# Two-layer graph network with degree-normalised and mean neighbour aggregation

A Trainium2 kernel in raw Bass, and a series of changes to it. Each change is traced through the code, then its result is given.

The kernel normalises the node rows, writes them to a DRAM table as fp16 high and low halves, and counts the edges per node with one-hot matmuls into `misc`. For each of two layers GpSimd gathers source rows into `ring`, the scalar engine builds one-hot selections in `sel`, and the tensor engine sums them per destination tile in `aggp`. A tile's sum is evacuated by the vector engine, transposed through `trp`, and projected into `outp` or `misc` by tile parity. `turn_weights` and `copy_weights` run once inside the first phase: they transpose the second layer's weights, fold beta into two bias rows and scale the weights by gamma. Every engine runs its own program, and only the named semaphores order one engine against another.

## The inputs

The reference program's inputs, by name, type and shape:

~~~text
x: float32 [6250, 512]
src: int32 [100000]
dst: int32 [100000]
L0_gnn_W: float32 [512, 512]
L0_gnn_b: float32 [512]
L1_gnn_ln_gamma: float32 [512]
L1_gnn_ln_beta: float32 [512]
L1_gnn_w_l: float32 [512, 512]
L1_gnn_b_l: float32 [512]
L1_gnn_w_r: float32 [512, 512]
~~~

## The kernel

This version passes the check below.

~~~python
from contextlib import ExitStack
import concourse.bass as bass
from concourse import mybir
ALU = mybir.AluOpType
ACT = mybir.ActivationFunctionType
F32 = mybir.dt.float32
F16 = mybir.dt.float16
I32 = mybir.dt.int32
U32 = mybir.dt.uint32
P = 128
QUAD = 4
RING = 16
RQ = RING // QUAD
SQ = 8
EPS = 1e-5
UP = 2048.0
HIST_COLS = 40
X_GROUP = 7
def ds(start, size):
    return bass.ds(start, size)
def gnn_kernel(nc, x, src, dst, W0, b0, gamma, beta, w_l, b_l, w_r, out):
    N, D = x.shape
    E = src.shape[0]
    KC = D // P
    NT = (N + P - 1) // P
    LAST = N - (NT - 1) * P
    NB = (E + P - 1) // P
    FULLB = E // P
    BC = (NB + P - 1) // P
    NQ = (NB + QUAD - 1) // QUAD
    STEPS = NQ + NT - 1
    GROUPS = (NB + RING - 1) // RING
    HP = 125
    HC = E // HP
    CHUNKS = HC // HIST_COLS
    XG = NT // X_GROUP
    DIG = NT + P
    assert HP * HC == E and CHUNKS * HIST_COLS == HC and XG * X_GROUP == NT and D == 512
    table = [nc.dram_tensor(f"table{n}", [NT * P, 2 * D], F16, kind="Internal").ap() for n in range(2)]
    xT_dram = nc.dram_tensor("xT_dram", [NT * P, D], F32, kind="Internal").ap()
    with ExitStack() as ctx:
        def sb(name, shape, dt):
            return ctx.enter_context(nc.sbuf_tensor(name, shape, dt))
        def bank(name):
            return ctx.enter_context(nc.psum_tensor(name, [P, 512], F32))
        def sem(name):
            return ctx.enter_context(nc.semaphore(name))
        nodes = sb("nodes", [P, NT * D], F32)
        nodes16 = nodes[:, :].bitcast(F16)
        ring = sb("ring", [P, RING * 2 * D], F16)
        sel = sb("sel", [P, SQ * QUAD * P], F16)
        weights = sb("weights", [P, 3 * KC * D], F32)
        w0_sb, wl_sb, wr_sb = (weights[:, n * KC * D:(n + 1) * KC * D] for n in range(3))
        b0_sb = sb("b0_sb", [P, D], F32)
        Bl = sb("Bl", [P, D], F32)
        Br = sb("Br", [P, D], F32)
        work = sb("work", [P, 13 * D], F32)
        def wk(n):
            return work[:, n * D:(n + 1) * D]
        agg = work[:, 0:2 * D]
        aggT, act_sum, x1, g1, zs = wk(2), wk(3), wk(4), wk(5), wk(6)
        zT = work[:, 7 * D:9 * D]
        beta_b = act_sum
        stage = work[:, 9 * D:11 * D].bitcast(F16)
        res = work[:, 9 * D:11 * D]
        xin = work[:, 11 * D:13 * D]
        t32 = work[:, 0:4 * D]
        dstT = sb("dstT", [P, NQ * QUAD], F32)
        srcT = sb("srcT", [P, NQ * QUAD], U32)
        idx = sb("idx", [P, 2 * RING], U32)
        iotaf = sb("iotaf", [P, P], F32)
        tile0 = sb("tile0", [P, NT], F32)
        thr = sb("thr", [P, 1], F32)
        ident = sb("ident", [P, P], F32)
        ident16 = sb("ident16", [P, P], F16)
        zero16 = sb("zero16", [P, 2], F16)
        iota_t = sb("iota_t", [P, P], F32)
        absd = sb("absd", [P, 2 * QUAD * P], F16)
        eps = sb("eps", [P, 1], F32)
        one_c = sb("one_c", [P, 1], F32)
        gcol = sb("gcol", [P, KC], F32)
        bcol = sb("bcol", [P, KC], F32)
        cnt = sb("cnt", [P, NT], F32)
        cols = sb("cols", [P, 12, NT], F32)
        deg, sdeg, dinv, sdx, rstd0, scale0, bias0, dinv_up, cinv_up, has, sum0, ssq0 = (cols[:, n, :] for n in range(12))
        be_c = sb("be_c", [P, 1], F32)
        be_i = sb("be_i", [1, NT + 1], I32)
        st = sb("st", [P, 12], F32)
        mv = sb("mv", [P, 4], F32)
        rs = sb("rs", [P, 12], F32)
        natd = sel[:, 0:2 * BC * P].bitcast(I32)
        nats = sel[:, 2 * BC * P:4 * BC * P].bitcast(I32)
        natf = weights[:, 0:2 * BC * P]
        d125 = work[:, 0:HC].bitcast(I32)
        dig_i = work[:, HC:3 * HC].bitcast(I32)
        dig = work[:, 3 * HC:4 * HC].bitcast(F16)
        iotax = weights[:, KC * D:KC * D + DIG * HIST_COLS // 2].bitcast(F16)
        onehot = ring[:, :]
        OH = DIG * HIST_COLS
        hcnt = work[0:NT, 12 * D:12 * D + P]
        onesf = work[:, 12 * D + P:12 * D + 2 * P]
        last_lane = work[:, 12 * D + 2 * P:12 * D + 3 * P]
        wnat = work[:, 4 * D:12 * D]
        nmean0 = bias0
        aggp = ctx.enter_context(nc.psum_tensor("aggp", [P, 2 * 512], F32))
        trp, outp, ztp, misc, misc2 = (bank(n) for n in ("trp", "outp", "ztp", "misc", "misc2"))
        outs = (outp, misc)
        ld_d125, ld_nat, ld_w, ld_small = (sem(n) for n in ("ld_d125", "ld_nat", "ld_w", "ld_small"))
        ld_x = [sem(f"ld_x{g}") for g in range(XG)]
        consts, natz, nat_cast, nat_tr, nat_cp = (sem(n) for n in ("consts", "natz", "nat_cast", "nat_tr", "nat_cp"))
        digits, oh_made, oh_used, hist = (sem(n) for n in ("digits", "oh_made", "oh_used", "hist"))
        dchain, cnt_ok, deg_ok, sdeg_ok, mean_ok, var_ok, sdx_ok, scale_ok = (
            sem(n) for n in ("dchain", "cnt_ok", "deg_ok", "sdeg_ok", "mean_ok", "var_ok", "sdx_ok", "scale_ok"))
        bcast, be_ok, be_row, meta = (sem(n) for n in ("bcast", "be_ok", "be_row", "meta"))
        t_made, hi_made, split0, t1_stored = (sem(n) for n in ("t_made", "hi_made", "split0", "t1_stored"))
        wl_ld, w_tr, w_cp, beta_made, bias_mm, w_done = (
            sem(n) for n in ("wl_ld", "w_tr", "w_cp", "beta_made", "bias_mm", "w_done"))
        got = [[sem(f"got{l}_{j}") for j in range(RING)] for l in range(2)]
        def two(name):
            return [sem(f"{name}{l}") for l in range(2)]
        idx_set, idx_read = two("idx_set"), two("idx_read")
        arrived, freed, s_free, s_ready, s_abs, s_iota = (
            two(n) for n in ("arrived", "freed", "s_free", "s_ready", "s_abs", "s_iota"))
        agg_done, agg_out, agg_tr, aggT_ok, mm_done, mm_read, tin_ld, tin_used, res_ok = (
            two(n) for n in ("agg_done", "agg_out", "agg_tr", "aggT_ok", "mm_done", "mm_read", "tin_ld", "tin_used", "res_ok"))
        v1_ok, sd1_ok, v2_ok, sd2_ok, z_ok, z_tr, zT_ok, split_ok, t2_stored, zT_stored = (
            sem(n) for n in ("v1_ok", "sd1_ok", "v2_ok", "sd2_ok", "z_ok", "z_tr", "zT_ok", "split_ok", "t2_stored", "zT_stored"))
        out_stored = sem("out_stored")
        passed, passed_v = sem("passed"), sem("passed_v")
        vchain = sem("vchain")
        block = ctx.enter_context(nc.Block())
        def by_fours(eng, body):
            assert NT % 4 == 1
            for T in range(4):
                slot[0] = T
                body(T)
            with eng.Fori(1, NT // 4) as four:
                for q in range(4):
                    slot[0] = q
                    body(four * 4 + q)
            slot[0] = 0
            body(NT - 1)
        slot = [0]
        def t32_of(T):
            return t32[:, slot[0] * D:(slot[0] + 1) * D]
        @block.sync
        def _(sp):
            sp.dma_start(d125[0:HP, :], dst.rearrange("(p c) -> p c", p=HP)).then_inc(ld_d125, 16)
            sp.wait_ge(natz, 2)
            whole = (BC - 1) * P
            for nat, e in ((natd, dst), (nats, src)):
                sp.dma_start(nat[:, 0:whole].rearrange("p (c l) -> p c l", l=P),
                             e[0:whole * P].rearrange("(c p l) -> p c l", p=P, l=P)).then_inc(ld_nat, 16)
                sp.dma_start(nat[0:FULLB - whole, whole:whole + P],
                             e[whole * P:FULLB * P].rearrange("(p l) -> p l", l=P)).then_inc(ld_nat, 16)
                sp.dma_start(nat[FULLB - whole:NB - whole, whole:whole + E - FULLB * P],
                             e[FULLB * P:E].rearrange("(p l) -> p l", p=1)).then_inc(ld_nat, 16)
            sp.dma_start(b0_sb[:, :], b0.rearrange("(a d) -> a d", a=1).broadcast_to((P, D))).then_inc(ld_small, 16)
            sp.dma_start(Br[:, :], b_l.rearrange("(a d) -> a d", a=1).broadcast_to((P, D))).then_inc(ld_small, 16)
            with nc.allow_non_contiguous_dma("512 numbers, once"):
                sp.dma_start(gcol[:, :], gamma.rearrange("(c p) -> p c", p=P)).then_inc(ld_small, 16)
                sp.dma_start(bcol[:, :], beta.rearrange("(c p) -> p c", p=P)).then_inc(ld_small, 16)
            for g in range(XG):
                t0 = g * X_GROUP
                n = X_GROUP if g < XG - 1 else X_GROUP - 1
                sp.dma_start(nodes[:, t0 * D:(t0 + n) * D].rearrange("p (t d) -> p t d", d=D),
                             x[t0 * P:(t0 + n) * P, :].rearrange("(t p) d -> p t d", p=P)).then_inc(ld_x[g], 16)
                if g == XG - 1:
                    sp.wait_ge(consts, 1)
                    sp.dma_start(nodes[0:LAST, (NT - 1) * D:NT * D], x[(NT - 1) * P:N, :]).then_inc(ld_x[g], 16)
            sp.wait_ge(hist, 1)
            sp.dma_start(w0_sb[:, :].rearrange("p (c n) -> p c n", n=D),
                         W0.rearrange("(c p) n -> p c n", p=P)).then_inc(ld_w, 16)
            for n, w in enumerate((w_l, w_r)):
                sp.dma_start(wnat[:, n * KC * D:(n + 1) * KC * D].rearrange("p (c n) -> p c n", n=D),
                             w.rearrange("(c p) n -> p c n", p=P)).then_inc(wl_ld, 16)
            for g in range(XG):
                sp.wait_ge(split0, X_GROUP * (g + 1))
                t0 = g * X_GROUP
                sp.dma_start(table[0][t0 * P:(t0 + X_GROUP) * P, :].rearrange("(t p) c -> p t c", p=P),
                             nodes16[:, t0 * 2 * D:(t0 + X_GROUP) * 2 * D].rearrange("p (t c) -> p t c", c=2 * D)
                             ).then_inc(t1_stored, 16)
            for l in range(2):
                with sp.Fori(0, GROUPS) as g:
                    for j in range(RING):
                        sp.wait_ge(got[l][j], g * 16 + 16)
                        if j % QUAD == QUAD - 1:
                            sp.sem_inc(arrived[l], 1)
        @block.gpsimd
        def _(pool):
            pool.memset(natd, -1).then_inc(natz, 1)
            pool.memset(nats, 0).then_inc(natz, 1)
            pool.iota(iotax[:, 0:NT * HIST_COLS], [[1, NT], [0, HIST_COLS]], base=0, channel_multiplier=0,
                      allow_small_or_imprecise_dtypes=True).then_inc(digits, 1)
            pool.iota(iotax[:, NT * HIST_COLS:], [[1, P], [0, HIST_COLS]], base=0, channel_multiplier=0,
                      allow_small_or_imprecise_dtypes=True).then_inc(digits, 1)
            pool.memset(nodes[:, (NT - 1) * D:NT * D], 0.0).then_inc(consts, 1)
            for t, v in ((ident, 0.0), (ident16, 0.0), (zero16, 0.0), (onesf, 1.0), (last_lane, 1.0), (eps, EPS), (one_c, 1.0)):
                pool.memset(t[:, :], v).then_inc(consts, 1)
            pool.iota(iotaf[:, :], [[1, P]], base=0, channel_multiplier=0,
                      allow_small_or_imprecise_dtypes=True).then_inc(consts, 1)
            pool.iota(tile0[:, :], [[P, NT]], base=0, channel_multiplier=0,
                      allow_small_or_imprecise_dtypes=True).then_inc(consts, 1)
            pool.iota(thr[:, :], [[0, 1]], base=P, channel_multiplier=P,
                      allow_small_or_imprecise_dtypes=True).then_inc(consts, 1)
            pool.wait_ge(consts, 11)
            for m in (ident, ident16):
                pool.affine_select(out=m[:, :], in_=m[:, :], compare_op=ALU.not_equal, fill=1.0,
                                   base=0, pattern=[[-1, P]], channel_multiplier=1).then_inc(consts, 1)
            pool.affine_select(out=last_lane[:, :], in_=last_lane[:, :], compare_op=ALU.is_ge, fill=0.0,
                               base=-(P - 1), pattern=[[0, P]], channel_multiplier=1).then_inc(consts, 1)
            def high(T):
                pool.wait_ge(t_made, T + 1)
                pool.tensor_copy(nodes16[:, ds(T * 2 * D, D)], t32_of(T)).then_inc(hi_made, 1)
            by_fours(pool, high)
            for l in range(2):
                if l == 0:
                    pool.wait_ge(t1_stored, 16 * XG)
                    pool.wait_ge(meta, 2)
                else:
                    pool.wait_ge(t2_stored, 16 * NT)
                    pool.wait_ge(arrived[0], NQ)
                    pool.wait_ge(s_free[0], STEPS + SQ)
                pool.sem_inc(freed[l], RQ)
                def gather_round(g, q):
                    for j in range(RING):
                        if j % QUAD == 0:
                            pool.wait_ge(freed[l], g * RQ + (j // QUAD + 1))
                            pool.sem_inc(passed, 1)
                        if j == 0:
                            pool.tensor_copy(idx[:, q * RING:(q + 1) * RING], srcT[:, ds(g * RING, RING)]).then_inc(idx_set[l], 1)
                            pool.wait_ge(idx_set[l], g + 1)
                            pool.sem_inc(passed, 1)
                        c = q * RING + j
                        pool.indirect_dma_start(
                            out=ring[:, j * 2 * D:(j + 1) * 2 * D], out_offset=None, in_=table[l],
                            in_offset=bass.IndirectOffsetOnAxis(ap=idx[:, c:c + 1], axis=0)).then_inc(got[l][j], 16)
                assert GROUPS % 2 == 1
                with pool.Fori(0, GROUPS - 1, 2) as g:
                    gather_round(g, 0)
                    gather_round(g + 1, 1)
                gather_round(GROUPS - 1, 0)
        def live(T, back, count=NT):
            return not isinstance(T, int) or 0 <= T - back < count
        def tiles(eng, body, first, drain):
            for T in range(first):
                body(T, T % 2)
            assert NT % 2 == 1 and first % 2 == 0
            with eng.Fori(first, NT - 1, 2) as T:
                body(T, 0)
                body(T + 1, 1)
            for T in range(NT - 1, NT + drain):
                body(T, T % 2)
        @block.scalar
        def _(act):
            act.wait_ge(ld_nat, 96)
            nc.scalar.activation(natf[:, 0:BC * P], natd, ACT.Copy).then_inc(nat_cast, 1)
            nc.scalar.activation(natf[:, BC * P:2 * BC * P], nats, ACT.Copy).then_inc(nat_cast, 1)
            for k in range(2 * BC):
                bk = (trp, ztp)[k % 2]
                act.wait_ge(nat_tr, k + 1)
                to = dstT if k < BC else srcT
                b = (k % BC) * P
                n = min(P, NQ * QUAD - b)
                nc.scalar.activation(to[:, b:b + n], bk[:, 0:n], ACT.Copy).then_inc(nat_cp, 1)
            act.wait_ge(consts, 14)
            passes = [0]
            def summed(T, func, into, **more):
                unused = passes[0] % 2 * 512
                if passes[0] >= 2:
                    act.wait_ge(var_ok, passes[0] - 1)
                passes[0] += 1
                nc.scalar.activation(aggp[:, unused:unused + D], nodes[:, T * D:(T + 1) * D], func,
                                     accum_out=into[:, T:T + 1], **more).then_inc(var_ok, 1)
            for g in range(XG):
                act.wait_ge(ld_x[g], 32 if g == XG - 1 else 16)
                t0 = g * X_GROUP
                for T in range(t0, t0 + X_GROUP):
                    summed(T, ACT.Copy, sum0)
                act.wait_ge(var_ok, passes[0])
                nc.scalar.activation(nmean0[:, t0:t0 + X_GROUP], sum0[:, t0:t0 + X_GROUP], ACT.Copy,
                                     scale=-1.0 / D).then_inc(mean_ok, 1)
                act.wait_ge(mean_ok, g + 1)
                for T in range(t0, t0 + X_GROUP):
                    summed(T, ACT.Square, ssq0, bias=nmean0[:, T:T + 1])
            act.wait_ge(var_ok, 2 * NT)
            nc.scalar.activation(sdx, ssq0, ACT.Sqrt, bias=eps[:, :], scale=1.0 / D).then_inc(sdx_ok, 1)
            act.wait_ge(deg_ok, 1)
            nc.scalar.activation(sdeg, deg, ACT.Sqrt).then_inc(sdeg_ok, 1)
            act.wait_ge(scale_ok, 1)
            def scaled(T):
                if live(T, 4):
                    act.wait_ge(split0, T - 3)
                nc.scalar.activation(t32_of(T), nodes[:, ds(T * D, D)], ACT.Relu,
                                     bias=bias0[:, ds(T, 1)], scale=scale0[:, ds(T, 1)]).then_inc(t_made, 1)
            by_fours(act, scaled)
            def selection(l, T):
                lo = act.value_load(be_i[0:1, ds(T, 1)], min_val=0, max_val=NQ - 1)
                hi = act.value_load(be_i[0:1, ds(T + 1, 1)], min_val=0, max_val=NQ - 1)
                nc.scalar.activation(iota_t[:, :], iotaf[:, :], ACT.Identity, bias=tile0[:, ds(T, 1)]).then_inc(s_iota[l], 1)
                act.wait_ge(s_iota[l], T + 1)
                with act.Fori(lo, hi + 1) as qd:
                    act.wait_ge(s_free[l], qd + T + 1)
                    o = ((qd + T) & 1) * (QUAD * P)
                    for j in range(QUAD):
                        ins = nc.scalar.activation(absd[:, ds(o + j * P, P)], iota_t[:, :], ACT.Abs,
                                                   bias=dstT[:, ds(qd * QUAD + j, 1)], scale=-1.0)
                    ins.then_inc(s_abs[l], 1)
                    act.wait_ge(s_abs[l], qd + T + 1)
                    nc.scalar.activation(sel[:, ds(((qd + T) & (SQ - 1)) * (QUAD * P), QUAD * P)],
                                         absd[:, ds(o, QUAD * P)], ACT.Relu,
                                         bias=one_c[:, :], scale=-1.0).then_inc(s_ready[l], 1)
            def load_x(T, q):
                if live(T, 2):
                    act.wait_ge(tin_used[0], T - 1)
                if live(T, 1):
                    act.wait_ge(tin_ld[0], T * 16)
                rows = LAST if isinstance(T, int) and T == NT - 1 else P
                act.dma_start(xin[0:rows, q * D:(q + 1) * D], x[ds(T * P, rows), :]).then_inc(tin_ld[0], 16)
            def store_table(T, q):
                act.wait_ge(split_ok, T + 1)
                if live(T, 1):
                    act.wait_ge(t2_stored, T * 16)
                act.dma_start(table[1][ds(T * P, P), :], stage[:, q * 2 * D:(q + 1) * 2 * D]).then_inc(t2_stored, 16)
            def store_zT(T, q):
                act.wait_ge(zT_ok, T + 1)
                if live(T, 1):
                    act.wait_ge(zT_stored, T * 16)
                act.dma_start(xT_dram[ds(T * P, P), :], zT[:, q * D:(q + 1) * D]).then_inc(zT_stored, 16)
            def first_phase(T, q):
                if live(T, 3):
                    load_x(T - 3, 1 - q)
                if live(T, 5):
                    store_table(T - 5, 1 - q)
                if live(T, 6):
                    store_zT(T - 6, q)
                if live(T, 0):
                    selection(0, T)
            act.wait_ge(be_row, 2)
            act.wait_ge(split0, NT)
            act.sem_inc(s_free[0], SQ)
            tiles(act, first_phase, 8, 6)
            act.wait_ge(zT_stored, 16 * NT)
            def load_xT(T, q):
                if live(T, 2):
                    act.wait_ge(mm_done[1], T - 1)
                if live(T, 1):
                    act.wait_ge(tin_ld[1], T * 16)
                act.dma_start(xin[:, q * D:(q + 1) * D], xT_dram[ds(T * P, P), :]).then_inc(tin_ld[1], 16)
            def store_out(T, q):
                act.wait_ge(res_ok[1], T + 1)
                if live(T, 1):
                    act.wait_ge(out_stored, T * 16)
                rows = LAST if isinstance(T, int) and T == NT - 1 else P
                act.dma_start(out[ds(T * P, rows), :], res[0:rows, q * D:(q + 1) * D]).then_inc(out_stored, 16)
            def second_phase(T, q):
                if live(T, 2):
                    load_xT(T - 2, q)
                if live(T, 5):
                    store_out(T - 5, 1 - q)
                if live(T, 0):
                    selection(1, T)
            act.wait_ge(s_free[0], STEPS + SQ)
            act.wait_ge(tin_used[0], NT)
            act.sem_inc(s_free[1], SQ)
            tiles(act, second_phase, 8, 5)
            act.wait_ge(out_stored, 16 * NT)
        @block.tensor
        def _(pe):
            pe.wait_ge(consts, 14)
            pe.wait_ge(nat_cast, 2)
            for k in range(2 * BC):
                bk = (trp, ztp)[k % 2]
                if k >= 2:
                    pe.wait_ge(nat_cp, k - 1)
                pe.transpose(bk[:, 0:P], natf[:, k * P:(k + 1) * P], ident[:, :]).then_inc(nat_tr, 1)
            pe.wait_ge(nat_cp, 2 * BC)
            ends = dstT[:, 0:NQ * QUAD].rearrange("p (q j) -> p q j", j=QUAD)[:, 0:NQ - 1, QUAD - 1]
            pe.matmul(outp[:, 0:NQ - 1], last_lane[:, :], ends, start=True, stop=True).then_inc(bcast, 1)
            for k in range(CHUNKS):
                pe.wait_ge(oh_made, k + 1)
                o = (k % 2) * OH
                v = onehot[0:HP, o:o + OH].rearrange("p (v c) -> p v c", c=HIST_COLS)
                for c in range(HIST_COLS):
                    mm = pe.matmul(misc[0:NT, 0:P], v[:, 0:NT, c], v[:, NT:DIG, c],
                                   start=(k == 0 and c == 0), stop=(k == CHUNKS - 1 and c == HIST_COLS - 1))
                mm.then_inc(oh_used, 1)
            pe.wait_ge(hist, 1)
            pe.transpose(misc2[:, 0:NT], hcnt, ident[0:NT, 0:NT]).then_inc(cnt_ok, 1)
            pe.wait_ge(be_ok, 1)
            pe.matmul(misc[0:1, 0:NT], be_c[0:NT, :], ident[0:NT, 0:NT], start=True, stop=True,
                      skip_group_check=True).then_inc(be_row, 1)
            pe.wait_ge(ld_w, 16)
            pe.wait_ge(split0, NT)
            def turn_weights():
                pe.wait_ge(wl_ld, 32)
                for n in range(2):
                    for c in range(KC):
                        k = n * KC + c
                        if k >= 2:
                            pe.wait_ge(w_cp, k - 1)
                        for r in range(KC):
                            o = (n * KC + r) * D + c * P
                            mm = pe.transpose((ztp, outp)[k % 2][:, r * P:(r + 1) * P], wnat[:, o:o + P], ident[:, :])
                        mm.then_inc(w_tr, 1)
                pe.wait_ge(beta_made, KC)
                pe.wait_ge(w_cp, 2 * KC)
                for w, bk in ((wl_sb, misc), (wr_sb, misc2)):
                    for c in range(KC):
                        mm = pe.matmul(bk[:, :], beta_b[:, c * P:(c + 1) * P], w[:, c * D:(c + 1) * D],
                                       start=(c == 0), stop=(c == KC - 1))
                    mm.then_inc(bias_mm, 1)
            def gathered(l, T, q):
                a = aggp[:, q * 512:(q + 1) * 512]
                lo = pe.value_load(be_i[0:1, ds(T, 1)], min_val=0, max_val=NQ - 1)
                hi = pe.value_load(be_i[0:1, ds(T + 1, 1)], min_val=0, max_val=NQ - 1)
                if live(T, 2):
                    pe.wait_ge(agg_out[l], T - 1)
                def quad(qd, first):
                    pe.wait_ge(arrived[l], qd + 1)
                    pe.wait_ge(s_ready[l], qd + T + 1)
                    o = ((qd + T) & (SQ - 1)) * (QUAD * P)
                    r = (qd & (RQ - 1)) * (QUAD * 2 * D)
                    for j in range(QUAD):
                        s = sel[:, ds(o + j * P, P)]
                        mm = pe.matmul(a, s, ring[:, ds(r + j * 2 * D, D)], start=first and j == 0, stop=False,
                                       skip_group_check=True)
                        if not first and j == 0:
                            mm.then_inc(freed[l], 1)
                        mm = pe.matmul(a, s, ring[:, ds(r + j * 2 * D + D, D)], start=False, stop=False,
                                       skip_group_check=True)
                    mm.then_inc(s_free[l], 1)
                quad(lo, True)
                with pe.If(lo < hi):
                    with pe.Fori(lo + 1, hi + 1) as qd:
                        quad(qd, False)
                if l == 0:
                    pe.matmul(a, ident16[:, :], nodes16[:, ds(T * 2 * D, D)], start=False, stop=False, skip_group_check=True)
                    mm = pe.matmul(a, ident16[:, :], nodes16[:, ds(T * 2 * D + D, D)], start=False, stop=True,
                                   skip_group_check=True)
                else:
                    mm = pe.matmul(a, ident16[:, :], zero16[:, 0:1].broadcast_to((P, D)), start=False, stop=True, skip_group_check=True)
                mm.then_inc(agg_done[l], 1)
            def turn_agg(l, T, q):
                pe.wait_ge(agg_out[l], T + 1)
                if live(T, 1):
                    pe.wait_ge(aggT_ok[l], T)
                for c in range(KC):
                    mm = pe.transpose(trp[:, c * P:(c + 1) * P], agg[:, q * D + c * P:q * D + (c + 1) * P], ident[:, :])
                mm.then_inc(agg_tr[l], 1)
            def project(l, T, q, w, more=None):
                pe.wait_ge(aggT_ok[l], T + 1)
                if isinstance(T, int) and T == 0 and l == 0:
                    pe.wait_ge(w_done, 2 * KC)
                if live(T, 2):
                    pe.wait_ge(mm_read[l], T - 1)
                out2 = outs[q]
                for c in range(KC):
                    mm = pe.matmul(out2[:, :], aggT[:, c * P:(c + 1) * P], w[:, c * D:(c + 1) * D],
                                   start=(c == 0), stop=(c == KC - 1 and more is None))
                if more is not None:
                    pe.wait_ge(tin_ld[l], T * 16 + 16)
                    for c in range(KC):
                        mm = pe.matmul(out2[:, :], xin[:, q * D + c * P:q * D + (c + 1) * P], more[:, c * D:(c + 1) * D],
                                       start=False, stop=(c == KC - 1))
                mm.then_inc(mm_done[l], 1)
            def turn_z(T):
                pe.wait_ge(split_ok, T + 1)
                if live(T, 1):
                    pe.wait_ge(zT_ok, T)
                for c in range(KC):
                    mm = pe.transpose(ztp[:, c * P:(c + 1) * P], zs[:, c * P:(c + 1) * P], ident[:, :])
                mm.then_inc(z_tr, 1)
            def first_phase(T, q):
                if live(T, 0):
                    gathered(0, T, q)
                if isinstance(T, int) and T == 0:
                    turn_weights()
                if live(T, 4):
                    turn_z(T - 4)
                if live(T, 2):
                    project(0, T - 2, q, w0_sb)
                if live(T, 1):
                    turn_agg(0, T - 1, 1 - q)
            def second_phase(T, q):
                if live(T, 0):
                    gathered(1, T, q)
                if live(T, 2):
                    project(1, T - 2, q, wl_sb, wr_sb)
                if live(T, 1):
                    turn_agg(1, T - 1, 1 - q)
            tiles(pe, first_phase, 6, 4)
            pe.wait_ge(agg_out[0], NT)
            pe.wait_ge(w_done, 2 * KC)
            tiles(pe, second_phase, 6, 2)
        @block.vector
        def _(dve):
            v = nc.vector
            link_n = [0]
            def link(ins, sem_=dchain):
                link_n[0] += 1
                ins.then_inc(dchain, 1)
                dve.wait_ge(dchain, link_n[0])
            v.memset(be_i[0:1, 0:1], 0).then_inc(meta, 1)
            v.memset(be_c[:, :], 0.0).then_inc(meta, 1)
            dve.wait_ge(ld_d125, 16)
            v.tensor_scalar(dig_i[0:HP, 0:HC], d125[0:HP, :], 7, None, ALU.arith_shift_right).then_inc(digits, 1)
            v.tensor_scalar(dig_i[0:HP, HC:2 * HC], d125[0:HP, :], P - 1, None, ALU.bitwise_and).then_inc(digits, 1)
            dve.wait_ge(digits, 4)
            v.tensor_copy(dig[0:HP, :], dig_i[0:HP, :]).then_inc(digits, 1)
            dve.wait_ge(digits, 5)
            for k in range(CHUNKS):
                if k >= 2:
                    dve.wait_ge(oh_used, k - 1)
                o = (k % 2) * OH
                for a, n, d0 in ((0, NT, 0), (NT, P, HC)):
                    ins = v.tensor_tensor(
                        onehot[0:HP, o + a * HIST_COLS:o + (a + n) * HIST_COLS].rearrange("p (v c) -> p v c", c=HIST_COLS),
                        dig[0:HP, d0 + k * HIST_COLS:d0 + (k + 1) * HIST_COLS].rearrange("p (a c) -> p a c", a=1).broadcast_to((HP, n, HIST_COLS)),
                        iotax[0:HP, a * HIST_COLS:(a + n) * HIST_COLS].rearrange("p (v c) -> p v c", c=HIST_COLS),
                        ALU.is_equal)
                ins.then_inc(oh_made, 1)
            dve.wait_ge(sdx_ok, 1)
            link(v.reciprocal(rstd0, sdx))
            link(v.tensor_scalar(rstd0, rstd0, UP, None, ALU.mult))
            dve.wait_ge(oh_used, CHUNKS)
            v.tensor_copy(hcnt, misc[0:NT, 0:P]).then_inc(hist, 1)
            dve.wait_ge(bcast, 1)
            dve.wait_ge(hist, 1)
            v.tensor_scalar(t32[:, 0:NQ - 1], outp[:, 0:NQ - 1], thr[:, :], 0.0, ALU.is_lt, ALU.add,
                            accum_out=be_c[:, 0:1]).then_inc(be_ok, 1)
            dve.wait_ge(cnt_ok, 1)
            link(v.tensor_copy(cnt[:, :], misc2[:, 0:NT]))
            v.tensor_scalar(deg, cnt[:, :], 1.0, None, ALU.add).then_inc(deg_ok, 1)
            dve.wait_ge(be_row, 1)
            v.tensor_copy(be_i[0:1, 1:NT + 1], misc[0:1, 0:NT]).then_inc(be_row, 1)
            dve.wait_ge(sdeg_ok, 1)
            link(v.reciprocal(dinv, sdeg))
            link(v.tensor_tensor(scale0, rstd0, dinv, ALU.mult))
            v.tensor_tensor(bias0, nmean0, scale0, ALU.mult).then_inc(scale_ok, 1)
            link(v.tensor_scalar(dinv_up, dinv, 1.0 / UP, None, ALU.mult))
            link(v.tensor_scalar(has, cnt[:, :], 1.0, None, ALU.min))
            link(v.tensor_scalar(cinv_up, cnt[:, :], 1.0, None, ALU.max))
            link(v.reciprocal(cinv_up, cinv_up))
            link(v.tensor_scalar(cinv_up, cinv_up, 1.0 / UP, None, ALU.mult))
            def low(T):
                dve.wait_ge(hi_made, T + 1)
                v.tensor_tensor(nodes16[:, ds(T * 2 * D + D, D)], t32_of(T), nodes16[:, ds(T * 2 * D, D)],
                                ALU.subtract).then_inc(split0, 1)
            by_fours(dve, low)
            def copy_weights():
                for n, w in enumerate((wl_sb, wr_sb)):
                    for c in range(KC):
                        k = n * KC + c
                        dve.wait_ge(w_tr, k + 1)
                        v.tensor_copy(w[:, c * D:(c + 1) * D], (ztp, outp)[k % 2][:, :]).then_inc(w_cp, 1)
                dve.wait_ge(ld_small, 64)
                for c in range(KC):
                    v.tensor_scalar(beta_b[:, c * P:(c + 1) * P], onesf, bcol[:, c:c + 1], None,
                                    ALU.mult).then_inc(beta_made, 1)
                dve.wait_ge(bias_mm, 2)
                link(v.tensor_copy(Bl[:, :], misc[:, :]))
                link(v.tensor_tensor(Br[:, :], misc2[:, :], Br[:, :], ALU.add))
                for w, up in ((wl_sb, 1.0), (wr_sb, 1.0 / UP)):
                    for c in range(KC):
                        v.tensor_scalar(w[:, c * D:(c + 1) * D], w[:, c * D:(c + 1) * D], gcol[:, c:c + 1], up,
                                        ALU.mult, ALU.mult).then_inc(w_done, 1)
            def evacuate(l, T, q, by):
                dve.wait_ge(agg_done[l], T + 1)
                if live(T, 2):
                    dve.wait_ge(agg_tr[l], T - 1)
                v.tensor_scalar(agg[:, q * D:(q + 1) * D], aggp[:, q * 512:(q + 1) * 512], by[:, ds(T, 1)], None,
                                ALU.mult).then_inc(agg_out[l], 1)
            def copy_aggT(l, T):
                dve.wait_ge(agg_tr[l], T + 1)
                if live(T, 1):
                    dve.wait_ge(mm_done[l], T)
                v.tensor_copy(aggT, trp[:, :]).then_inc(aggT_ok[l], 1)
            def copy_zT(T, q):
                dve.wait_ge(z_tr, T + 1)
                if live(T, 2):
                    dve.wait_ge(zT_stored, (T - 1) * 16)
                v.tensor_copy(zT[:, q * D:(q + 1) * D], ztp[:, :]).then_inc(zT_ok, 1)
            y, v2, t2, u2 = (rs[:, 2 * n:2 * n + 2] for n in range(4))
            NEWTON = 3
            def norms(T, q):
                n = [0]
                def then(ins):
                    n[0] += 1
                    ins.then_inc(v0, 1)
                    dve.wait_ge(v0, T * LINKS + n[0])
                dve.wait_ge(mm_done[0], T + 1)
                v.tensor_tensor(act_sum, outs[q][:, :], b0_sb[:, :], ALU.add).then_inc(mm_read[0], 1)
                dve.wait_ge(mm_read[0], T + 1)
                dve.wait_ge(tin_ld[0], T * 16 + 16)
                v.scalar_tensor_tensor(x1, act_sum, 0.0, xin[:, q * D:(q + 1) * D], ALU.max, ALU.add).then_inc(tin_used[0], 1)
                dve.wait_ge(tin_used[0], T + 1)
                then(v.bn_stats(st[:, 0:6], x1))
                dve.sem_inc(passed_v, 1)
                then(v.bn_aggr(mv[:, 0:2], st[:, 0:6]))
                then(v.tensor_scalar(g1, x1, mv[:, 0:1], mv[:, 0:1], ALU.max, ALU.subtract))
                then(v.bn_stats(st[:, 6:12], g1))
                dve.sem_inc(passed_v, 1)
                then(v.bn_aggr(mv[:, 2:4], st[:, 6:12]))
                then(v.tensor_scalar(v2[:, 0:1], mv[:, 1:2], EPS, None, ALU.add))
                then(v.scalar_tensor_tensor(v2[:, 1:2], v2[:, 0:1], EPS, mv[:, 3:4], ALU.mult, ALU.add))
                then(v.tensor_scalar(t2.bitcast(I32), v2.bitcast(I32), 1, None, ALU.arith_shift_right))
                then(v.tensor_scalar(y.bitcast(I32), t2.bitcast(I32), -1.0, float(0x5F3759DF), ALU.mult, ALU.add))
                for _ in range(NEWTON):
                    then(v.scalar_tensor_tensor(t2, y, -0.5, v2, ALU.mult, ALU.mult))
                    then(v.tensor_tensor(u2, t2, y, ALU.mult))
                    then(v.scalar_tensor_tensor(y, u2, 1.5, y, ALU.add, ALU.mult))
                then(v.tensor_scalar(u2[:, 1:2], y[:, 1:2], UP, None, ALU.mult))
                v.tensor_scalar(zs, g1, mv[:, 2:3], u2[:, 1:2], ALU.subtract, ALU.mult).then_inc(v0, 1)
                n[0] += 1
                v.scalar_tensor_tensor(nodes[:, ds(T * D, D)], g1, y[:, 0:1], x1, ALU.mult, ALU.add).then_inc(res_ok[0], 1)
                if live(T, 2):
                    dve.wait_ge(t2_stored, (T - 1) * 16)
                dve.wait_ge(v0, T * LINKS + n[0])
                s = q * 2 * D
                then(v.tensor_copy(stage[:, s:s + D], zs))
                v.tensor_tensor(stage[:, s + D:s + 2 * D], zs, stage[:, s:s + D], ALU.subtract).then_inc(split_ok, 1)
                dve.wait_ge(split_ok, T + 1)
                assert n[0] == LINKS
            LINKS = 12 + 3 * NEWTON
            v0 = sem("v0")
            def first_phase(T, q):
                if live(T, 0):
                    evacuate(0, T, q, dinv_up)
                if isinstance(T, int) and T == 0:
                    copy_weights()
                if live(T, 4):
                    copy_zT(T - 4, q)
                if live(T, 3):
                    norms(T - 3, 1 - q)
                if live(T, 1):
                    copy_aggT(0, T - 1)
            def result(T, q):
                dve.wait_ge(mm_done[1], T + 1)
                v.scalar_tensor_tensor(act_sum, Bl[:, :], has[:, ds(T, 1)], outs[q][:, :], ALU.mult, ALU.add).then_inc(mm_read[1], 1)
                dve.wait_ge(mm_read[1], T + 1)
                v.tensor_tensor(x1, act_sum, Br[:, :], ALU.add).then_inc(tin_used[1], 1)
                dve.wait_ge(tin_used[1], T + 1)
                if live(T, 2):
                    dve.wait_ge(out_stored, (T - 1) * 16)
                else:
                    dve.wait_ge(t2_stored, NT * 16)
                v.scalar_tensor_tensor(res[:, q * D:(q + 1) * D], x1, 0.0, nodes[:, ds(T * D, D)], ALU.max,
                                       ALU.add).then_inc(res_ok[1], 1)
            def second_phase(T, q):
                if live(T, 0):
                    evacuate(1, T, q, cinv_up)
                if live(T, 3):
                    result(T - 3, 1 - q)
                if live(T, 1):
                    copy_aggT(1, T - 1)
            tiles(dve, first_phase, 6, 4)
            tiles(dve, second_phase, 6, 3)
_INS = ['x', 'src', 'dst', 'L0_gnn_W', 'L0_gnn_b', 'L1_gnn_ln_gamma', 'L1_gnn_ln_beta', 'L1_gnn_w_l', 'L1_gnn_b_l', 'L1_gnn_w_r']
def kernel(**inputs):
    import numpy as _np
    import concourse.bacc as _bacc
    from concourse import mybir as _mybir
    from concourse.bass_utils import run_bass_kernel_spmd as _run
    nc = _bacc.Bacc("TRN2", target_bir_lowering=False, num_devices=1)
    arrays, args = {}, []
    for name in _INS:
        a = _np.ascontiguousarray(inputs[name])
        arrays[f"in_{name}_dram"] = a
        args.append(nc.dram_tensor(f"in_{name}_dram", a.shape, _mybir.dt.from_np(a.dtype), kind="ExternalInput").ap())
    shape = inputs['x'].shape
    out = nc.dram_tensor("out_0_dram", shape, _mybir.dt.float32, kind="ExternalOutput").ap()
    gnn_kernel(nc, *args, out)
    r = _run(nc, [arrays], core_ids=[0])
    return r.results[0]["out_0_dram"]
~~~

## The check

Each version is built for the chip and then run in the instruction-level simulator with its race detector on. The run must end, and the outputs must be finite and agree with the reference within bounds. A version can fail by a data race (a PSUM bank conflict among them), a semaphore race, a deadlock, NaN or inf, wrong values, a read of memory that it has not written, or a refusal by the build. The simulator fills memory that was never written with NaN and refuses most reads of bytes that still belong to an earlier tile.

## Change 1, to the kernel above

~~~diff
--- before.py
+++ after.py
@@ -450,8 +450,6 @@
                 mm.then_inc(agg_tr[l], 1)
             def project(l, T, q, w, more=None):
                 pe.wait_ge(aggT_ok[l], T + 1)
-                if isinstance(T, int) and T == 0 and l == 0:
-                    pe.wait_ge(w_done, 2 * KC)
                 if live(T, 2):
                     pe.wait_ge(mm_read[l], T - 1)
                 out2 = outs[q]
~~~

The change removes the wait on `w_done` that `project` makes on the tensor engine before the first tile of the first layer. Two things are to be checked: whether `aggT_ok[0]` alone orders the vector engine's reads of `misc` in `copy_weights` before `project` writes that bank, and whether every matmul that reads `wl_sb` or `wr_sb` after their scaling still follows a wait on `w_done`.

`project` writes `outs[q]` with `outs = (outp, misc)`, so tile 0 writes `outp` and tile 1 writes `misc`, after waiting for `aggT_ok[0]` to reach 1 and 2. Only `copy_aggT` raises that semaphore. The vector engine first comes to it in `first_phase` at T = 1, while `copy_weights` stands at T = 0. The read of `misc` into `Bl` goes through `link`, so the vector engine waits on `dchain` for that copy to complete before it issues anything later. A count of 1 already means that both bias banks have been read, and `misc` needs a count of 2. The earlier copies out of `outp` are covered by `pe.wait_ge(w_cp, 2 * KC)`.

In the first phase `project` is called with `w0_sb`, which no line scales and which `pe.wait_ge(ld_w, 16)` covers. The scaled `wl_sb` and `wr_sb` are read only by `project(1, T - 2, q, wl_sb, wr_sb)`. Between the two `tiles` calls stands `pe.wait_ge(w_done, 2 * KC)`, and the scaling gives 2 × 4 = 8 increments against that wait for 8. Both orders hold without the removed lines.

Verdict: it passes the check.

Result: the version passed the check.

## Change 2, to the kernel above

~~~diff
--- before.py
+++ after.py
@@ -559,8 +559,8 @@
                     v.tensor_scalar(beta_b[:, c * P:(c + 1) * P], onesf, bcol[:, c:c + 1], None,
                                     ALU.mult).then_inc(beta_made, 1)
                 dve.wait_ge(bias_mm, 2)
-                link(v.tensor_copy(Bl[:, :], misc[:, :]))
-                link(v.tensor_tensor(Br[:, :], misc2[:, :], Br[:, :], ALU.add))
+                link(v.tensor_copy(Bl[:, :], outp[:, :]))
+                link(v.tensor_tensor(Br[:, :], trp[:, :], Br[:, :], ALU.add))
                 for w, up in ((wl_sb, 1.0), (wr_sb, 1.0 / UP)):
                     for c in range(KC):
                         v.tensor_scalar(w[:, c * D:(c + 1) * D], w[:, c * D:(c + 1) * D], gcol[:, c:c + 1], up,
~~~

The change makes `copy_weights` take the values for `Bl` and `Br` from `outp` and `trp` in place of `misc` and `misc2`. Two things are to be checked: whether `outp` and `trp` hold the bias products when `bias_mm` reaches 2, and whether the tensor engine writes neither bank while the vector engine reads it.

The bias groups still write `misc` and `misc2`. When `bias_mm` reaches 2, `outp` holds the last transposed weight block, k = 7, written in four pieces of 128 columns. The copy into `Bl` thus finds a full bank, but of weights. `trp` has been written only by `pe.transpose(bk[:, 0:P], ...)` for the edge lists: 128 of its 512 columns. The add into `Br` reads `trp[:, :]`, and columns 128 to 511 have had no writer.

Tile 0's `project` writes `outp` only after `w_done`, which follows the read. The next writer of `trp` is `turn_agg` for tile 0, which waits for `agg_out[0]` to reach 1. `evacuate` raised that before `copy_weights` began, so nothing orders that write against the read: a second fault.

The unwritten read is met first. After the bias matmuls the tensor engine must run `gathered` for tile 1, at least ten 512-column matmuls, 1.3 to 2.2 µs by the Trainium skill's TensorE page. The vector engine, already parked on `bias_mm`, has one 512-column PSUM copy before its read of `trp`, so it reads the bank while most of it is unwritten.

Verdict: it reads memory that it has not written, or goes out of bounds.

Result: the version read memory that it had not written, or went out of bounds.

~~~text
RuntimeError: Attempt to read data for psum tensor trp (id: 2) accessed memory that's partially uninitialized
~~~

## Change 3, on top of change 1

~~~diff
--- before.py
+++ after.py
@@ -405,7 +405,7 @@
                         mm.then_inc(w_tr, 1)
                 pe.wait_ge(beta_made, KC)
                 pe.wait_ge(w_cp, 2 * KC)
-                for w, bk in ((wl_sb, misc), (wr_sb, misc2)):
+                for w, bk in ((wl_sb, outp), (wr_sb, trp)):
                     for c in range(KC):
                         mm = pe.matmul(bk[:, :], beta_b[:, c * P:(c + 1) * P], w[:, c * D:(c + 1) * D],
                                        start=(c == 0), stop=(c == KC - 1))
@@ -557,8 +557,8 @@
                     v.tensor_scalar(beta_b[:, c * P:(c + 1) * P], onesf, bcol[:, c:c + 1], None,
                                     ALU.mult).then_inc(beta_made, 1)
                 dve.wait_ge(bias_mm, 2)
-                link(v.tensor_copy(Bl[:, :], misc[:, :]))
-                link(v.tensor_tensor(Br[:, :], misc2[:, :], Br[:, :], ALU.add))
+                link(v.tensor_copy(Bl[:, :], outp[:, :]))
+                link(v.tensor_tensor(Br[:, :], trp[:, :], Br[:, :], ALU.add))
                 for w, up in ((wl_sb, 1.0), (wr_sb, 1.0 / UP)):
                     for c in range(KC):
                         v.tensor_scalar(w[:, c * D:(c + 1) * D], w[:, c * D:(c + 1) * D], gcol[:, c:c + 1], up,
~~~

The change moves the bias products from `misc` and `misc2` to `outp` and `trp`, in both `turn_weights` and `copy_weights`. Two things are to be checked: whether `aggT_ok[0]` orders the read of `outp` into `Bl` before the first `project` writes that bank, and whether the first `turn_agg` writes `trp` only after the vector engine has read it into `Br`.

Tile 0's `project` writes `outp` after `pe.wait_ge(aggT_ok[l], T + 1)`. The increment comes from `copy_aggT(0, T - 1)` at T = 1, behind `copy_weights` in the vector engine's program. `link` makes that engine wait on `dchain` until the copy of `outp` into `Bl` is complete. The first place holds.

`trp` is written earlier than that, by `turn_agg` for tile 0, which the tensor engine reaches at T = 1, after `turn_weights` and `gathered` for tile 1. Its only wait is `agg_out[0]` at 1, because `live(T, 1)` is false for tile 0. `evacuate` raised that count at T = 0, before `copy_weights` was entered. `gathered` for tile 1 waits on `arrived` and `s_ready`, which come from the sync and scalar engines and follow no vector instruction this late. The last vector work the tensor engine has waited for is `beta_made` at KC, and that precedes both bias reads.

So the transposes into `trp` and the vector engine's add from `trp` into `Br` are unordered. Both cover all 128 partitions of one bank, and the Trainium skill's PSUM page forbids two engines there at once, a read included.

Verdict: it fails with a data race.

Result: the version failed with a data race.

~~~text
PsumBankConflict: PSUM bank conflict (core 0): PE WRITE(trp) and the earlier DVE READ(trp) both use PSUM bank 2, partitions 0-31, and nothing orders them: the earlier instruction is DVE instruction #124 and engine PE is only synchronized with DVE instructions through #122. Two engines may not access one 2048-byte PSUM bank within the same 32-partition quadrant at the same time, reads included and whether or not their bytes overlap (here partitions 0-127 on DVE and 0-127 on PE): the bank is one single-ported RAM per partition and the hardware does not arbitrate. On trn2 the NEFF runs to completion and NRT reports TRAINIUM_NC_ERROR_TYPE_PSUM_COLLISION (NRT_EXEC_COMPLETED_WITH_ERR, code 1004), a colliding read can return corrupted data and a colliding Activation or DVE write is mostly dropped; measured for every pairing of a PE write, an Activation read or write and a DVE read or write in one block, clean across quadrants and across banks. Order the two with a semaphore wait, or put them on different banks. (neuron-cc's scheduler fences such pairs, in a pass concourse does not run; Tile serializes the accesses to each PSUM bank.)
[cut]
~~~

## Change 4, to the kernel above

~~~diff
--- before.py
+++ after.py
@@ -288,12 +288,18 @@
             act.wait_ge(deg_ok, 1)
             nc.scalar.activation(sdeg, deg, ACT.Sqrt).then_inc(sdeg_ok, 1)
             act.wait_ge(scale_ok, 1)
-            def scaled(T):
+            def scaled(T, q):
                 if live(T, 4):
                     act.wait_ge(split0, T - 3)
-                nc.scalar.activation(t32_of(T), nodes[:, ds(T * D, D)], ACT.Relu,
+                nc.scalar.activation(t32[:, q * D:(q + 1) * D], nodes[:, ds(T * D, D)], ACT.Relu,
                                      bias=bias0[:, ds(T, 1)], scale=scale0[:, ds(T, 1)]).then_inc(t_made, 1)
-            by_fours(act, scaled)
+            assert NT % 4 == 1
+            for T in range(4):
+                scaled(T, T)
+            with act.Fori(1, NT // 4) as four:
+                for q in range(4):
+                    scaled(four * 4 + q, q)
+            scaled(NT - 1, 0)
             def selection(l, T):
                 lo = act.value_load(be_i[0:1, ds(T, 1)], min_val=0, max_val=NQ - 1)
                 hi = act.value_load(be_i[0:1, ds(T + 1, 1)], min_val=0, max_val=NQ - 1)
@@ -367,7 +373,7 @@
             act.wait_ge(out_stored, 16 * NT)
         @block.tensor
         def _(pe):
-            pe.wait_ge(consts, 14)
+            pe.wait_ge(consts, 13)
             pe.wait_ge(nat_cast, 2)
             for k in range(2 * BC):
                 bk = (trp, ztp)[k % 2]
~~~

The change writes out the `by_fours` loop for `scaled` with an explicit slot argument, and lowers the tensor engine's opening wait on `consts` from 14 to 13. Two things are to be checked: whether each `t32` slot that `scaled` writes is the one `high` and `low` read for that tile, and whether `last_lane` is complete before the matmul into `outp` reads it.

The written-out loop passes q = T for tiles 0 to 3, q = 0 to 3 inside the `Fori`, and 0 for `NT - 1`; the assert `NT % 4 == 1` makes that index a multiple of 4. `high` and `low` still go through `by_fours`, which sets `slot[0]` to the same numbers before each body, and `t32_of` slices by `slot[0] * D`. A slot is reused only after `split0` reaches T - 3, the count that `low` for tile T - 4 gives. The slots agree.

GpSimd raises `consts` once for the memset of `nodes`, seven times for the constant memsets and three times for the iotas: 11. The two identity selects make 12 and 13, and the select on `last_lane` makes 14. The tensor engine can now pass at 13, with that select still open.

Its later waits do not close the gap. `nat_cast` and `nat_cp` come from the scalar engine, whose own `act.wait_ge(consts, 14)` stands after those copies. The matmul into `outp[:, 0:NQ - 1]` then reads `last_lane` with nothing ordering it after the select, which rewrites the all-ones tile in place.

Verdict: it fails with a data race.

Result: the version failed with a data race.

~~~text
RaceCondition: Single-core race (core 0)
READ(work) without proper synchronization with prior op WRITE(work) which is Pool instruction #23, but this READ is only synchronized with Pool instructions through #22.
Prior Instruction I-177 :  PL TensorScalarAffineSelect out=[dt.float32@work_set+6400:[[6656, 128], [1, 128]]] in=[R[Pool_zero], dt.float32@work_set+6400:[[6656, 128], [1, 128]]] base=-127 pattern=[[0, 128]] channel_multiplier=1 compare_op=AluOpType.is_ge fill_value=nan  update:S[consts]++1
Current Instruction I-3557 :  PE Matmult wait:S[nat_cp]>=14 out=[dt.float32@outp_set:[[512, 128], [1, 195]]] in=[dt.float32@dstT_set+3:[[784, 128], [4, 195]], dt.float32@work_set+6400:[[6656, 128], [1, 128]]] start_tensor_calc=True stop_tensor_calc=True tile_size=(128, 128) tile_position=(0, 0)  update:S[bcast]++1
~~~
